# A change to a kernel

A Trainium2 kernel in raw Bass. Each change is traced through the code before it is run; then its result is given, and at the end why.

## The inputs

From the reference program:

~~~python
kernel_name = 'mk_macaron_d1_jaxref_r4_9fc58e'
_drawn_inputs = setup_inputs
def setup_inputs(seed: int=0):
    np.random.seed(seed)
    _w = jnp.asarray
    def _L0_attn_setup():
        import math
        import jax, jax.numpy as jnp
        import numpy as np
        N_HEAD = 16
        X_INT = -100.0
        Y_INT = 1.0
        POWER = 2
        DIVISOR = 1000.0
        def polymax(x):
            m = Y_INT / X_INT
            lin_cond = (x >= X_INT) & (x <= 0)
            x_lin = jnp.where(lin_cond, x, 0.0)
            lin = jnp.where(lin_cond, m * x_lin + Y_INT, 0.0)
            pos_cond = x > 0
            x_pos = jnp.where(pos_cond, x, 0.0)
            poly = jnp.where(pos_cond, x_pos ** POWER + Y_INT, 0.0)
            return (poly + lin) / DIVISOR
        key = jax.random.key(seed)
        k1, k2, k3 = jax.random.split(key, 3)
        B, T, C = (2, 512, 256)
        x = jax.random.normal(k1, (B, T, C), dtype=jnp.float32)
        W_attn = jax.random.normal(k2, (C, 3 * C), dtype=jnp.float32) * (1.0 / math.sqrt(C))
        W_proj = jax.random.normal(k3, (C, C), dtype=jnp.float32) * (1.0 / math.sqrt(C))
        return {'x': x, 'W_attn': W_attn, 'W_proj': W_proj}
    _L0_attn_in = _L0_attn_setup()
    def _L0_ffn_setup():
        import jax, jax.numpy as jnp
        import numpy as np
        key = jax.random.key(seed)
        k1, k2, k3, k4, k5 = jax.random.split(key, 5)
        d_in, d_out, r = (256, 256, 32)
        x = jax.random.normal(k1, (8, 2048, d_in), dtype=jnp.float32)
        W = jax.random.normal(k2, (d_out, d_in), dtype=jnp.float32) * (1.0 / np.sqrt(d_in))
        b = jax.random.normal(k3, (d_out,), dtype=jnp.float32) * 0.01
        V_r = jax.random.normal(k4, (d_in, r), dtype=jnp.float32) * (1.0 / np.sqrt(d_in))
        C = jax.random.normal(k5, (d_out, r), dtype=jnp.float32) * (1.0 / np.sqrt(r))
        return {'x': x, 'W': W, 'b': b, 'V_r': V_r, 'C': C}
    _L0_ffn_in = _L0_ffn_setup()
    _d = {'L0_attn_x': _L0_attn_in['x'], 'L0_attn_W_attn': _L0_attn_in['W_attn'], 'L0_attn_W_proj': _L0_attn_in['W_proj'], 'L0_ffn_W': _L0_ffn_in['W'], 'L0_ffn_b': _L0_ffn_in['b'], 'L0_ffn_V_r': _L0_ffn_in['V_r'], 'L0_ffn_C': _L0_ffn_in['C']}
    _x0 = _d['L0_attn_x']
    _d['L0_attn_x'] = jax.random.normal(jax.random.fold_in(jax.random.key(seed), 1), (4, 2048, 256), dtype=_x0.dtype)
    del _x0
    return _d
def setup_inputs(seed=0):
    import zlib
    import numpy as np
    out = dict(_drawn_inputs(seed))
    spreads = {}
    factors = {'L0_ffn_b': 6.456}
    for name, (base, spread) in spreads.items():
        noise = np.random.default_rng([zlib.crc32(name.encode()), seed]).standard_normal(out[name].shape)
        drawn = base * np.exp(spread * noise) if base else spread * noise
        out[name] = jnp.asarray(drawn.astype(out[name].dtype))
    for name, factor in factors.items():
        out[name] = (out[name] * factor).astype(out[name].dtype)
    return out
~~~

## The kernel

This version passes the check below. Parts that the changes do not touch are left out, as marked.

~~~python
from contextlib import ExitStack
from dataclasses import dataclass
import concourse.bass as bass
from concourse import mybir
F32 = mybir.dt.float32
BF16 = mybir.dt.bfloat16
ALU = mybir.AluOpType
ACT = mybir.ActivationFunctionType
AX = mybir.AxisListType
P = 128
BATCH, SEQ, DM = 4, 2048, 256
HEADS, HD = 16, 16
KC = DM // P
CH = 512
NB = CH // P
NCH = BATCH * SEQ // CH
CPB = SEQ // CH
QH = 4
QUADS = HEADS // QH
ITERS = BATCH * QUADS
RANK = 32
STRIP = 32
QD = QH * HD
QR = QD + 2
SPLITS = 3
PAIRS = [(0, 0), (0, 1), (0, 2), (1, 0), (1, 1), (2, 0)]
KROWS = len(PAIRS) * HD
EPS = 1e-5
SCALE = HD ** -0.5
X_INT = -100.0
SLOPE = 1.0 / X_INT
BOUND = 0.99 * -X_INT
DIVISOR = 1000.0
RISE = -SLOPE / 2
ONE = 1.0 - RISE * RISE
S_BUFS, RP_BUFS, L_BUFS = 2, 5, 5
LAG, SQUARE_LAG = 3, 1
TILES = []
# ... lines 39 to 42 left out
NT = len(TILES)
NHALF = 2 * NT
DIAG = [t for t, (c, kb, off) in enumerate(TILES) if kb >= NB * c]
FIRST = [min(t for t, x in enumerate(TILES) if x[0] == c) for c in range(CPB)]
LAST = [max(t for t, x in enumerate(TILES) if x[0] == c) for c in range(CPB)]
KEY_FIRST = [min(t for t, x in enumerate(TILES) if x[1] // NB == kc) for kc in range(CPB)]
KEY_LAST = [max(t for t, x in enumerate(TILES) if x[1] // NB == kc) for kc in range(CPB)]
OFF_DIAG = [t for t in range(NT) if t not in DIAG]
WHOLE = OFF_DIAG[3::4] + [t for t in DIAG if TILES[t][2] >= 2 * P]
def shared(T):
    return T % NT not in WHOLE
def act_raises(H):
    return shared(H // 2) and H % 2 == 1
def diag_index(T):
    return T // NT * len(DIAG) + DIAG.index(T % NT)
def diag_tile(D):
    return D // len(DIAG) * NT + DIAG[D % len(DIAG)]
def is_diag(T):
    return T % NT in DIAG
def diag_halves(H):
    return 2 * diag_index(H // 2) + H % 2 + 1
PIECES = {"z1T": 1, "z2T": 1, "z3T": 1, "qT": 2, "k": 4, "kT": 1, "state": 1, "v": 4, "ffn": 4, "out": 4, "proj": 4}
EMPTIER = {"z1T": "act", "z2T": "act", "z3T": "act", "qT": "act", "k": "act", "kT": "act", "v": "act",
           "state": "dve", "ffn": "dve", "out": "dve", "proj": "dve"}
COUNT = {"z1T": 2, "z2T": 2, "z3T": 2, "qT": 2, "k": 2, "kT": 2, "state": NB, "v": 2, "ffn": 2, "out": 2, "proj": 2}
A_FULL = {"z1T": (32, 34), "ffn": (38, 42), "z2T": (61, 63), "ln1": 8, "ln2": 45}
B_FULL = {"qT": (0, 6), "k": (8, 12), "v": (16, 20), "kT": (46, 52), "state": (48, 54, 56, 58)}
C_FULL = {"proj": (24, 28), "ln3": 32, "z3T": (65, 67), "out": (71, 75)}
A_FIRST = {"z1T": (12, 13), "ffn": (14, 18), "z2T": (34, 35), "ln1": 0, "ln2": 22}
A_EARLY = {"z1T": (12, 13), "ffn": (16, 20), "z2T": (38, 39), "ln1": 0, "ln2": 24}
B_EARLY = {"qT": (0, 2), "k": (4, 8), "kT": (14, 15), "v": (24, 28), "state": (32, 33, 34, 35)}
C_HALF = {"proj": (0, 6), "ln3": 10, "z3T": (24, 26), "out": (28, 34)}
C_LATE = {"proj": (0, 4), "ln3": 8, "z3T": (20, 21), "out": (22, 26)}
C_SHORT = {"proj": (0, 4), "ln3": 8, "z3T": (20, 21), "out": (22, 26)}
HALVES_AFTER = 28
AGGR, SCALES, ROOT, NORM, BIAS = NB, NB + 3, NB + 4, NB + 4, 2 * NB + 4
@dataclass(eq=False)
class Job:
    kind: str
# ... lines 82 to 87 left out
    def who(self):
        return EMPTIER[self.kind]
    @property
    def empty_at(self):
        return self.start + PIECES[self.kind] + (1 if self.who == "act" else -1)
class Order:
    def __init__(self):
        self.n = 0
        self.halves = {}
        self.jobs = []
        self.ln = {}
        self.places = {}
        self.next_half = 0
    def stage(self, chunk, at, table):
        for kind, starts in table.items():
            if kind.startswith("ln"):
                self.ln[kind, chunk] = at + starts
                continue
            for i, start in enumerate(starts):
                self.jobs.append(Job(kind, chunk, i, at + start))
    def put_halves(self, slots):
        for s in slots:
            assert s not in self.halves
            self.halves[s] = self.next_half
            self.next_half += 1
    def stretch(self, length, slots=()):
        self.put_halves([self.n + s for s in slots])
        at = self.n
        self.n += length
        return at
# ... lines 118 to 131 left out
        for (kind, chunk), at in self.ln.items():
            for step in range(BIAS + NB):
                self.steps.setdefault(at + step, []).append((kind, chunk, step))
    def made(self, kind, chunk, i):
        return self.place[kind, chunk, i].k + 1
    def emptied(self, kind, chunk, i):
        x = self.place[kind, chunk, i]
        return x.who, x.emptied
def spread(first, last, n):
    return [first + (last - first) * i // n for i in range(n)]
def order():
    o = Order()
    at = o.stretch(36)
    o.stage(0, at, A_FIRST)
    starts = []
    for c, length in enumerate((40, 40, 40, 44, 48)):
        at = o.stretch(length)
        o.stage(c, at, B_EARLY)
        o.stage(c + 1, at, A_EARLY)
        starts.append(at + HALVES_AFTER)
    starts[CPB] = o.n
    for c in range(CPB):
        o.put_halves(spread(starts[c], starts[c + 1], 2 * (LAST[c] + 1 - FIRST[c])))
    for n in range(1, ITERS):
        at = o.stretch(NHALF, range(NHALF))
# ... lines 157 to 181 left out
    o.values_slot = []
    for T in range(ITERS * NT):
# ... lines 184 to 187 left out
    for T in range(ITERS * NT):
# ... lines 189 to 192 left out
    o.lin, o.masked = {}, {}
    raised, squared = {"act": 0, "dve": 0}, {"act": 0, "pool": 0}
    lin, masked = {"act": 0, "dve": 0}, 0
    for T in range(ITERS * NT):
# ... lines 197 to 217 left out
ORDER = order()
EARLY = CPB + 1
def build(nc, x_in, w_attn, w_proj, ffn_w, ffn_b, ffn_v, ffn_c, out):
    ctx = ExitStack()
    with ctx:
        def sb(name, shape, dt=F32):
            return ctx.enter_context(nc.sbuf_tensor(name, shape, dt))
        def ps(name, shape, dt=F32):
            return ctx.enter_context(nc.psum_tensor(name, shape, dt))
        def sem(name):
            return ctx.enter_context(nc.semaphore(name))
# ... lines 229 to 231 left out
        x1_d = nc.dram_tensor("x1_scratch", [NCH * CH, DM], F32, kind="Internal").ap()
        part_d = nc.dram_tensor("part_scratch", [NCH, P, 2, KC, SPLITS, CH], BF16, kind="Internal").ap()
        qT_d = nc.dram_tensor("qT_scratch", [NCH, KC, P, CH], F32, kind="Internal").ap()
        v_d = nc.dram_tensor("v_scratch", [NCH, P, QUADS, NB, QD], F32, kind="Internal").ap()
        st_d = nc.dram_tensor("state_scratch", [BATCH, CPB * NB + 1, QR, HEADS * STRIP], F32, kind="Internal").ap()
        y_d = nc.dram_tensor("y_scratch", [DM, NCH * CH], F32, kind="Internal").ap()
# ... lines 238 to 242 left out
        smask = sb("smask", [QR, DM])
        slope_mask = sb("slope_mask", [P, 2, P])
        rise = sb("rise", [P, 1])
        qs = sb("qs", [KROWS, QH, SEQ], BF16)
        ks = sb("ks", [KROWS, QH, SEQ], BF16)
        vt = sb("vt", [P, SEQ // P, QD])
        qT = sb("qT", [QR, SEQ])
        st = sb("st", [QR, SEQ // P, QH * STRIP])
        rp = [sb(f"rp{i}", [P, QH, CH]) for i in range(RP_BUFS)]
        lin = [sb(f"lin{i}", [P, QH, P]) for i in range(L_BUFS)]
# ... lines 253 to 273 left out
        LNS = ("ln1", "ln2", "ln3")
        bnst = {k: sb(f"bnst_{k}", [P, NB, 6]) for k in LNS}
        mv = {k: sb(f"mv_{k}", [P, NB, 2]) for k in LNS}
        var = {k: sb(f"var_{k}", [P, NB]) for k in LNS}
        sd = {k: sb(f"sd_{k}", [P, NB]) for k in LNS}
        rstd = {k: sb(f"rstd_{k}", [P, NB]) for k in LNS}
        shift = {k: sb(f"shift_{k}", [P, NB]) for k in LNS}
# ... lines 281 to 287 left out
        y_ps = [ps(f"y_ps{i}", [P, CH]) for i in range(2)]
# ... lines 289 to 292 left out
        out_loaded = sem("out_loaded")
        ident_ready = sem("ident_ready")
        filled = sem("filled")
        first_q_stored = sem("first_q_stored")
        first_k_stored = sem("first_k_stored")
        const_ready = sem("const_ready")
        setup_pe = sem("setup_pe")
# ... lines 300 to 312 left out
        x2b_ready = sem("x2b_ready")
        stats_done = {k: sem(f"stats_{k}") for k in LNS}
        aggr_done = {k: sem(f"aggr_{k}") for k in LNS}
        var_done = {k: sem(f"var_done_{k}") for k in LNS}
        sd_done = {k: sem(f"sd_done_{k}") for k in LNS}
        rstd_done = {k: sem(f"rstd_done_{k}") for k in LNS}
        norm_ready = {k: sem(f"norm_ready_{k}") for k in LNS}
        z_ready = {k: sem(f"z_ready_{k}") for k in LNS}
# ... lines 321 to 325 left out
        qT_loaded = [sem(f"qT_loaded{c}") for c in range(CPB)]
        st_loaded = [sem(f"st_loaded{c}") for c in range(CPB)]
# ... lines 328 to 332 left out
        pv_done = sem("pv_done")
        y_copied = sem("y_copied")
# ... lines 335 to 346 left out
        low_added = sem("low_added")
        low_stored = sem("low_stored")
        waits_met = {e.engine: sem(f"waits_met_{i}") for i, e in enumerate((nc.gpsimd, nc.sync))}
        CONSTS, FILLED = 8, 4
        LOADS = len(PAIRS)
        BASE = 16
        def lows(eng, correct, slot):
            eng.wait_ge(bound_ready, 4)
            fine = eng.value_load(no_low[0:1, 0:1], min_val=0, max_val=1)
            with eng.If(fine < 1):
                with eng.Fori(0, ITERS) as n:
                    correct(n)
                for s in range(o.again, o.n):
                    slot(s)
                if eng == nc.sync:
                    eng.wait_ge(out_stored, 16 * 2 * NCH)
        def wait_alone(eng, signal, value):
            eng.wait_ge(signal, value)
            eng.sem_inc(waits_met[eng.engine], 1)
        def wait_emptied(eng, kind, chunk, i):
            who, value = o.emptied(kind, chunk, i)
            eng.wait_ge(emptied[who], value)
        def wait_raised(eng, H, v=1):
            who, value = o.raised[H]
            eng.wait_ge(raised[who], value - 1 + v)
        def wait_lin(eng, H, v=1):
            who, value = o.lin[H]
            eng.wait_ge(lin_done[who], value - 1 + v)
        def split(eng, b, i, step):
            if step == 0:
                wait_emptied(eng, "qT" if i < KC else "kT", b, i % KC)
                if i == 0 and b > 0:
                    eng.wait_ge(parts_stored, b * 16)
# ... lines 380 to 390 left out
        SPLIT = (1, 6, 6)
# ... lines 392 to 400 left out
        def _(sp):
# ... lines 402 to 411 left out
            def load_k(n, kc, where):
                b, g = n // QUADS, n % QUADS
                a = b * CPB + kc
                cols = slice(CH * kc, CH * kc + CH)
                for r, (_, k_part) in enumerate(PAIRS):
                    src = part_d[bass.ds(a, 1), bass.ds((g % 2) * QD, QD), 1, bass.ds(g // 2, 1), k_part, :]
                    sp.dma_start(ks[HD * r:HD * r + HD, :, cols],
                                 src.rearrange("o (u d) g t -> (o g d) u t", u=QH)).then_inc(where, 16)
            def load_v(n, kc, where):
                b, g = n // QUADS, n % QUADS
                a = b * CPB + kc
                sp.dma_start(vt[:, NB * kc:NB * kc + NB, :],
                             v_d[bass.ds(a, 1), :, bass.ds(g, 1), :, :].rearrange("o p g i d -> (o p) (g i) d")).then_inc(where, 16)
            def load_q(n, c, where):
                b, g = n // QUADS, n % QUADS
                a = b * CPB + c
                cols = slice(CH * c, CH * c + CH)
                for r, (q_part, _) in enumerate(PAIRS):
                    src = part_d[bass.ds(a, 1), bass.ds((g % 2) * QD, QD), 0, bass.ds(g // 2, 1), q_part, :]
                    sp.dma_start(qs[HD * r:HD * r + HD, :, cols],
                                 src.rearrange("o (u d) g t -> (o g d) u t", u=QH)).then_inc(where, 16)
            def load_qT(n, c, where):
                b, g = n // QUADS, n % QUADS
                a = b * CPB + c
                cols = slice(CH * c, CH * c + CH)
                sp.dma_start(qT[1:QD + 1, cols],
                             qT_d[bass.ds(a, 1), bass.ds(g // 2, 1), bass.ds((g % 2) * QD, QD), :]
                             .rearrange("o k p t -> (o k p) t")).then_inc(where, 16)
            def load_st(n, c, where):
                b, g = n // QUADS, n % QUADS
                sp.dma_start(st[:, NB * c:NB * c + NB, :],
                             st_d[bass.ds(b, 1), NB * c:NB * c + NB, :, bass.ds(g * QH * STRIP, QH * STRIP)]
                             .rearrange("o m r n -> (o r) m n")).then_inc(where, 16)
            def all_stored(chunks):
                sp.wait_ge(v_stored, chunks * 16)
                sp.wait_ge(qT_stored, chunks * 16)
                sp.wait_ge(parts_stored, chunks * 16)
                sp.wait_ge(st_stored, chunks * 16)
            def load_c(seq):
                c = seq % NCH
                b = c // CPB
                if seq < NCH:
                    last_window = (b * QUADS + QUADS - 1) * CPB + c % CPB
                    sp.wait_ge(y_stored[last_window % 2], (last_window // 2 + 1) * (16 * QH))
                    sp.wait_ge(x1_stored, (c + 1) * 16)
                if seq > 0:
                    wait_emptied(sp, "proj", seq - 1, 1)
                sp.dma_start(y_c[:], y_d[:, CH * c:CH * c + CH].rearrange("(k p) t -> p k t", p=P)).then_inc(c_loaded, 16)
                sp.dma_start(x1c[:], x1_d[CH * c:CH * c + CH, :].rearrange("(i p) d -> p i d", p=P)).then_inc(c_loaded, 16)
            def store_y(n, c):
                w = n * CPB + c
                sp.wait_ge(y_copied, w + 1)
                for h in range(QH):
                    sp.dma_start(y_d[(n % QUADS) * QD + h * HD:(n % QUADS) * QD + h * HD + HD,
                                     (n // QUADS) * SEQ + c * CH:(n // QUADS) * SEQ + c * CH + CH],
                                 y_sb[w % 2][STRIP * h:STRIP * h + HD, :]).then_inc(y_stored[w % 2], 16)
            at = {}
            def put(slot, what, *args):
                at.setdefault(slot, []).append((what, *args))
            for x in o.jobs:
# ... lines 472 to 495 left out
            for n in range(ITERS):
                for c in range(CPB):
                    at.setdefault(o.copy_slot[n * CPB + c] + 1, []).insert(0, ("y", n, c))
                    if n + 1 < ITERS:
                        put(o.half_slot[2 * (n * NT + LAST[c]) + 1] + 2, "q", n + 1, c)
                        put(o.values_slot[n * NT + KEY_LAST[c]] + 1, "k", n + 1, c)
            def slot(s):
                for what, *args in at.get(s, ()):
                    if what == "x1":
# ... lines 505 to 509 left out
                    if what == "qT":
                        b, = args
                        wait_emptied(sp, "qT", b, 1)
                        sp.dma_start(qT_d[b].rearrange("k p t -> p k t"), qkT[:, 0:KC, :]).then_inc(qT_stored, 16)
                    if what == "v":
# ... lines 515 to 531 left out
                    if what == "first q":
                        c, = args
                        cols = slice(CH * c, CH * c + CH)
                        if c == 0:
                            sp.wait_ge(filled, FILLED)
                        wait_emptied(sp, "qT", c, 0)
                        sp.dma_start(qT[1:QD + 1, cols], qkT[0:QD, 0, :]).then_inc(qT_loaded[c], 16)
                        sp.wait_ge(split_step, 12 * c + 3)
                        sp.dma_start(part_d[c, :, 0, 0], parts[:, 0, :, :]).then_inc(first_q_stored, 16)
# ... lines 541 to 557 left out
                    if what == "q":
                        n, c = args
                        all_stored(n // QUADS * CPB + c + 1)
                        sp.wait_ge(qk_done, 2 * (2 * ((n - 1) * NT + LAST[c]) + 2))
                        sp.wait_ge(pv_done, (n - 1) * NT + FIRST[c] + 1)
                        load_q(n, c, q_loaded[c])
                        load_qT(n, c, qT_loaded[c])
                        load_st(n, c, st_loaded[c])
                    if what == "k":
                        n, c = args
                        sp.wait_ge(pv_done, (n - 1) * NT + KEY_LAST[c] + 1)
                        load_k(n, c, k_loaded[c])
                        load_v(n, c, v_loaded[c])
# ... lines 571 to 582 left out
            def correct(n):
# ... lines 584 to 589 left out
                for c in range(CPB):
# ... lines 591 to 595 left out
                    for dram, rows in strips:
                        sp.dma_start(dram, y_sb[1][rows, :]).then_inc(low_stored, 16)
                    wait_alone(sp, low_stored, (n * CPB + (c + 1)) * (16 * QH))
            lows(sp, correct, slot)
        @block.gpsimd
        def _(pool):
            pool.memset(ident[:], 0.0).then_inc(ident_ready, 1)
            pool.wait_ge(ident_ready, 1)
            pool.affine_select(out=ident[:], in_=ident[:], compare_op=ALU.not_equal, fill=1.0, base=0,
                               pattern=[[-1, P]], channel_multiplier=1).then_inc(ident_ready, 1)
            pool.memset(smask[:], SLOPE).then_inc(const_ready, 1)
            pool.memset(slope_mask[:], SLOPE).then_inc(const_ready, 1)
            pool.memset(rise[:], RISE).then_inc(const_ready, 1)
            pool.wait_ge(const_ready, 3)
            pool.affine_select(out=slope_mask[:], in_=slope_mask[:], compare_op=ALU.is_ge, fill=0.0, base=0,
                               pattern=[[0, 2], [1, P]], channel_multiplier=-1).then_inc(const_ready, 1)
            pool.affine_select(out=smask[:], in_=smask[:], compare_op=ALU.is_ge, fill=0.0, base=-1,
                               pattern=[[0, QUADS], [-HD, QH], [0, HD]], channel_multiplier=1).then_inc(const_ready, 1)
            pool.wait_ge(const_ready, 5)
            pool.affine_select(out=smask[:], in_=smask[:], compare_op=ALU.is_ge, fill=0.0, base=HD,
                               pattern=[[0, QUADS], [HD, QH], [0, HD]], channel_multiplier=-1).then_inc(const_ready, 1)
            by_parity = smask[:].rearrange("p (g e d) -> p g e d", g=KC, e=2)
            for odd in range(2):
                pool.wait_ge(const_ready, 6 + odd)
                rows = by_parity[:, :, odd, :]
                pool.affine_select(out=rows, in_=rows, compare_op=ALU.not_equal, fill=ONE, base=-(QR - 1) * odd,
                                   pattern=[[0, KC], [0, QD]], channel_multiplier=1).then_inc(const_ready, 1)
            pool.wait_ge(bias_loaded, 16)
            pool.tensor_scalar(bias_half[:], bias_half[:], 0.5, 0.0, ALU.mult, ALU.add).then_inc(bias_loaded, 1)
            pool.wait_ge(bias_loaded, 17)
            def normalise(k, src, dst, chunk, i):
# ... lines 627 to 636 left out
                if i == NB - 1:
                    ins.then_inc(z_ready[k], 1)
            def add_bias(k, x, ready, chunk, i):
                if i == 0:
                    pool.wait_ge(z_ready[k], chunk + 1)
                ins = pool.tensor_tensor(x[:, i, :], x[:, i, :], bias_half[:], ALU.add)
                if i == NB - 1:
                    ins.then_inc(ready, 1)
            def mask(block, heads_in_it, fill=0.0):
                pool.affine_select(out=block, in_=block, compare_op=ALU.is_ge, fill=fill, base=0,
                                   pattern=[[0, heads_in_it], [1, P]], channel_multiplier=-1).then_inc(masked, 1)
            heads = st_new[:].rearrange("r m (h s) -> r m h s", h=HEADS)[:, :, :, 0:HD]
            def slot(s):
                H = o.halves.get(s)
                if H is not None and H % 2:
                    T = H // 2
                    off = TILES[T % NT][2]
                    buf = rp[T % RP_BUFS]
                    if is_diag(T) and shared(T):
                        wait_raised(pool, H)
                        mask(buf[:, 2:4, off:off + P], 2, -RISE)
                        wait_lin(pool, H)
                        mask(lin[diag_index(T) % L_BUFS][:, 2:4, :], 2)
                        wait_raised(pool, H - 1)
                        mask(buf[:, 0:2, off:off + P], 2)
                        pool.wait_ge(masked, o.masked[T] + 3)
                    elif is_diag(T):
                        wait_raised(pool, H)
                        mask(buf[:, :, off:off + P], QH)
                    if shared(T):
                        wait_raised(pool, H - 1)
                        half = buf[:, 0:2, off:CH]
                        pool.tensor_tensor(half, half, half, ALU.mult).then_inc(squared["pool"], 1)
                for k, chunk, step in o.steps.get(s, ()):
                    src, dst = {"ln1": (x_sb, z), "ln2": (x1, z), "ln3": (x2[chunk % 2], z3)}[k]
                    if 0 <= step - NORM < NB:
                        normalise(k, src, dst, chunk, step - NORM)
                    if 0 <= step - BIAS < NB and k != "ln2":
                        add_bias(k, src, xb_ready if k == "ln1" else x2b_ready, chunk, step - BIAS)
                for b, i, step in split_at.get(s, ()):
                    if b >= EARLY and step != 1:
                        split(pool, b, i, step)
                for x in o.empties.get(s - 1, ()):
                    if x.kind == "state":
                        b, i = x.chunk, x.i
                        wait_emptied(pool, "state", b, i)
                        if i == 0 and b > 0:
                            pool.wait_ge(st_stored, b * 16)
                        if i > 0 or b % CPB:
                            pool.wait_ge(st_added, b * NB + i)
                        add = st_add[i % 2][:].rearrange("r (h d) -> r h d", h=HEADS)
                        if i == 0 and b % CPB == 0:
                            if b == 0:
                                pool.wait_ge(st_zero, 16 * BATCH)
                            pool.tensor_copy(heads[:, 0], add).then_inc(st_added, 1)
                        else:
                            pool.tensor_tensor(heads[:, i], heads[:, (i - 1) % NB], add, ALU.add).then_inc(st_added, 1)
            for s in range(o.again):
                slot(s)
            def correct(n):
                for m, t in enumerate(DIAG):
                    for half in range(2):
                        off = TILES[t][2]
                        wait_alone(pool, low_ready, n * NHALF + (2 * t + half + 1))
                        buf = rp[1][:, 0:2, off:off + P]
                        pool.affine_select(out=buf, in_=buf, compare_op=ALU.is_ge, fill=0.0, base=0,
                                           pattern=[[0, 2], [1, P]], channel_multiplier=-1).then_inc(low_masked, 1)
            lows(pool, correct, slot)
        @block.scalar
        def _(act):
# ... lines 707 to 709 left out
            def empty_weights():
                for k in range(KC):
                    act.wait_ge(setup_pe, 2 + k)
                    nc.scalar.activation(w_ffn[:, k, :], y_ps[k][:, 0:DM], ACT.Copy, scale=0.5).then_inc(setup_act, 1)
                act.wait_ge(const_ready, CONSTS)
                act.wait_ge(filled, FILLED)
# ... lines 716 to 745 left out
            def copy_y(n, c):
                w = n * CPB + c
                act.wait_ge(pv_done, n * NT + LAST[c] + 1)
                if w >= 2:
                    act.wait_ge(y_stored[w % 2], (w // 2) * (16 * QH))
                nc.scalar.activation(y_sb[w % 2][:], y_ps[w % 2][:], ACT.Copy).then_inc(y_copied, 1)
            def slot(s):
                for x in o.empties.get(s, ()):
                    if x.who == "act":
                        empty(x)
                H = o.halves.get(s)
                if H is not None and act_raises(H):
                    T = H // 2
                    off = TILES[T % NT][2]
                    if T >= RP_BUFS:
                        act.wait_ge(pv_done, T - RP_BUFS + 1)
                    for v in range(2):
                        act.wait_ge(qk_done, 2 * H + v + 1)
                        nc.scalar.activation(rp[T % RP_BUFS][:, 2 + v, off:CH], score[H % S_BUFS][:, v, off:CH],
                                             ACT.Relu).then_inc(raised["act"], 1)
                        if is_diag(T):
                            D = diag_index(T)
                            if D >= L_BUFS:
                                act.wait_ge(pv_done, diag_tile(D - L_BUFS) + 1)
                            nc.scalar.activation(lin[D % L_BUFS][:, 2 + v, :], score[H % S_BUFS][:, v, off:off + P],
                                                 ACT.Copy, scale=SLOPE, bias=ONE).then_inc(lin_done["act"], 1)
                for T in o.squares.get(s, ()):
                    off = TILES[T % NT][2]
                    if is_diag(T):
                        act.wait_ge(masked, o.masked[T] + 1)
                    if shared(T):
                        wait_raised(act, 2 * T + 1)
                        part = rp[T % RP_BUFS][:, 2:4, off:CH]
                        nc.scalar.activation(part, part, ACT.Square, bias=rise[:]).then_inc(squared["act"], 1)
                    else:
                        wait_raised(act, 2 * T + 1)
                        whole = rp[T % RP_BUFS][:, :, off:CH]
                        nc.scalar.activation(whole, whole, ACT.Square).then_inc(squared["act"], 1)
                for b, i, step in split_at.get(s, ()):
                    if b >= EARLY and step == 1:
                        split(act, b, i, 1)
                for n, c in o.copies.get(s, ()):
                    copy_y(n, c)
                for k, chunk, step in o.steps.get(s, ()):
                    if step == ROOT:
                        act.wait_ge(var_done[k], chunk + 1)
                        nc.scalar.activation(sd[k][:], var[k][:], ACT.Sqrt).then_inc(sd_done[k], 1)
            for s in range(o.again):
                if s == o.place["z1T", 0, 0].empty_at:
                    empty_weights()
                slot(s)
            lows(act, lambda n: None, slot)
        @block.vector
        def _(dve):
            dve.sem_inc(low_added, BASE)
            nc.vector.memset(st_new[:], 0.0).then_inc(filled, 1)
            nc.vector.memset(k_sb[:], 1.0).then_inc(filled, 1)
            nc.vector.memset(qT[:], 1.0).then_inc(filled, 1)
            nc.vector.memset(y_sb[0][:], 0.0).then_inc(filled, 1)
            def aggregate(k, chunk):
                dve.wait_ge(stats_done[k], (chunk + 1) * NB)
                for i in range(NB):
                    nc.vector.bn_aggr(mv[k][:, i, :], bnst[k][:, i, :]).then_inc(aggr_done[k], 1)
                dve.wait_ge(aggr_done[k], (chunk + 1) * NB)
                nc.vector.tensor_scalar(var[k][:], mv[k][:, :, 1], EPS, None, ALU.add).then_inc(var_done[k], 1)
            def scales(k, chunk):
                dve.wait_ge(sd_done[k], chunk + 1)
                if chunk > 0:
                    dve.wait_ge(z_ready[k], chunk)
                nc.vector.reciprocal(rstd[k][:], sd[k][:]).then_inc(rstd_done[k], 1)
                dve.wait_ge(rstd_done[k], chunk + 1)
                nc.vector.scalar_tensor_tensor(shift[k][:], mv[k][:, :, 0], -1.0, rstd[k][:], ALU.mult, ALU.mult).then_inc(norm_ready[k], 1)
            def empty(x):
                kind, a, i, src = x.kind, x.chunk, x.i, bank[x.k % 2]
# ... lines 820 to 822 left out
                if kind == "ffn":
                    if i == 0:
                        dve.wait_ge(xb_ready, a + 1)
                        if a > 0:
                            dve.wait_ge(x1_stored, a * 16)
                    nc.vector.tensor_tensor(x1[:, 2 * i:2 * i + 2, :], two, x_sb[:, 2 * i:2 * i + 2, :], ALU.add).then_inc(done, 1)
                if kind == "proj":
                    if i == 0:
# ... lines 831 to 833 left out
                    nc.vector.scalar_tensor_tensor(x2[a % 2][:, 2 * i:2 * i + 2, :], two, 1.0 / DIVISOR, x1c[:, 2 * i:2 * i + 2, :],
                                                   ALU.mult, ALU.add).then_inc(done, 1)
                if kind == "out":
                    if i == 0:
                        dve.wait_ge(x2b_ready, a + 1)
                    nc.vector.tensor_tensor(x2[a % 2][:, 2 * i:2 * i + 2, :], two, x2[a % 2][:, 2 * i:2 * i + 2, :], ALU.add).then_inc(done, 1)
                if kind == "state":
                    if a * NB + i >= 2:
                        dve.wait_ge(st_added, a * NB + i - 1)
                    nc.vector.tensor_tensor(st_add[i % 2][:], src[0:QR, 0:DM], smask[:], ALU.mult).then_inc(done, 1)
            def slot(s):
                for x in o.empties.get(s, ()):
                    if x.who == "dve":
                        empty(x)
                H = o.halves.get(s)
                if H is not None and not act_raises(H):
                    T, u = H // 2, H % 2
                    off = TILES[T % NT][2]
                    if u == 0 and T >= RP_BUFS:
                        dve.wait_ge(pv_done, T - RP_BUFS + 1)
                    for v in range(2):
                        dve.wait_ge(qk_done, 2 * H + v + 1)
                        nc.vector.tensor_scalar(rp[T % RP_BUFS][:, 2 * u + v, off:CH], score[H % S_BUFS][:, v, off:CH],
                                                0.0, RISE, ALU.max, ALU.add).then_inc(raised["dve"], 1)
                        if is_diag(T):
                            D = diag_index(T)
                            if u == 0 and D >= L_BUFS:
                                dve.wait_ge(pv_done, diag_tile(D - L_BUFS) + 1)
                            nc.vector.scalar_tensor_tensor(lin[D % L_BUFS][:, 2 * u + v, :], score[H % S_BUFS][:, v, off:off + P],
                                                           ONE / SLOPE, slope_mask[:, 0, :], ALU.add, ALU.mult).then_inc(lin_done["dve"], 1)
                for x in o.empties.get(s - 1, ()):
                    if x.kind in ("qT", "kT"):
                        j = x.i if x.kind == "qT" else KC + x.i
                        wait_emptied(dve, x.kind, x.chunk, x.i)
                        nc.vector.tensor_reduce(qk_max[:, x.chunk, j:j + 1], qkT[:, j, :],
                                                AX.X, ALU.max, apply_absolute_value=True).then_inc(bounded, 1)
                for b, i, step in split_at.get(s, ()):
                    if b < EARLY:
                        split(dve, b, i, step)
                for k, chunk, step in o.steps.get(s, ()):
                    x = {"ln1": x_sb, "ln2": x1, "ln3": x2[chunk % 2]}[k]
                    if step == 0:
                        if k == "ln1":
                            dve.wait_ge(x_loaded, (chunk + 1) * 16)
                        else:
                            wait_emptied(dve, "ffn" if k == "ln2" else "proj", chunk, 1)
                    if 0 <= step < NB:
                        nc.vector.bn_stats(bnst[k][:, step, :], x[:, step, :]).then_inc(stats_done[k], 1)
                    if step == AGGR:
                        aggregate(k, chunk)
                    if step == SCALES:
                        scales(k, chunk)
            for s in range(o.again):
                if s == o.place["z1T", 0, 0].empty_at:
                    dve.wait_ge(const_ready, CONSTS)
                slot(s)
            dve.wait_ge(bounded, NCH * 2 * KC)
            nc.vector.tensor_reduce(qk_top[:], qk_max[:].rearrange("p c g -> p g c"), AX.X, ALU.max).then_inc(bound_ready, 1)
            dve.wait_ge(bound_ready, 1)
            nc.vector.tensor_tensor(qk_prod[:], qk_top[:, 0:KC], qk_top[:, KC:2 * KC], ALU.mult).then_inc(bound_step, 1)
            dve.wait_ge(bound_transposed, 1)
            nc.vector.tensor_reduce(head_bound[:], bank[0][0:1, 0:DM].rearrange("p (h d) -> p h d", h=HEADS), AX.X, ALU.add).then_inc(bound_ready, 1)
            dve.wait_ge(bound_ready, 2)
            nc.vector.tensor_reduce(bound[:], head_bound[:], AX.X, ALU.max).then_inc(bound_ready, 1)
            dve.wait_ge(bound_ready, 3)
            nc.vector.tensor_scalar(no_low[:], bound[:], BOUND, None, ALU.is_lt).then_inc(bound_ready, 1)
            def correct(n):
                for h in range(NHALF):
# ... lines 902 to 904 left out
                    dve.wait_ge(low_scored, n * NHALF + (h + 1))
                    nc.vector.tensor_scalar(line, sc, -SLOPE, -1.0, ALU.mult, ALU.add).then_inc(low_line, 1)
                    dve.wait_ge(low_line, n * NHALF + (h + 1))
                    nc.vector.scalar_tensor_tensor(rp[1][:, 0:2, off:CH], sc, X_INT, line,
                                                   ALU.is_lt, ALU.mult).then_inc(low_ready, 1)
                    if h == 2 * LAST[c] + 1:
                        dve.wait_ge(low_summed, n * CPB + (c + 1))
                        dve.wait_ge(low_y_loaded, (n * CPB + (c + 1)) * (16 * QH))
                        nc.vector.tensor_tensor(y_sb[1][:], y_ps[0][:], y_sb[0][:], ALU.add).then_inc(low_added, 1)
            lows(dve, correct, slot)
        @block.tensor
        def _(pe):
            def mm(*args, start=True, stop=True):
                return nc.tensor.matmul(*args, start=start, stop=stop, skip_group_check=True)
            def strips(dst, w, src, start=True, stop=True):
                for j in range(0, w.shape[-1], STRIP):
                    part = slice(j, min(j + STRIP, w.shape[-1]))
                    ins = mm(dst[part], w[:, part], src, start=start, stop=stop)
                return ins
# ... lines 924 to 927 left out
                ins = nc.tensor.transpose(score[0][0:32, 0, DM + P * k:DM + P * k + P], c_in[:, k, :], ident[:])
            ins.then_inc(setup_pe, 1)
            pe.wait_ge(setup_act, 2)
            for k in range(KC):
                for j in range(KC):
                    dst = y_ps[k][:, P * j:P * j + P]
                    mm(dst, w_in[:, j, P * k:P * k + P], ident[:], start=True, stop=False)
                    ins = mm(dst, vrT[:, P * k:P * k + P], cT[:, P * j:P * j + P], start=False, stop=True)
                ins.then_inc(setup_pe, 1)
            def transposes(dst, src, i):
                for blk in range(NB):
                    ins = nc.tensor.transpose(dst[:, P * blk:P * blk + P], src[:, blk, P * i:P * i + P], ident[:])
                return ins
            def job(x, piece):
# ... lines 942 to 948 left out
                if kind in ("z1T", "z2T", "z3T"):
                    name = {"z1T": "ln1", "z2T": "ln2", "z3T": "ln3"}[kind]
                    if first:
                        pe.wait_ge(z_ready[name], a + 1)
                    ins = transposes(dst, z3 if kind == "z3T" else z, i)
                if kind in ("ffn", "out", "proj", "v", "k"):
# ... lines 955 to 1002 left out
            def values(T):
# ... lines 1004 to 1006 left out
                y = y_ps[w % 2]
                if t == KEY_FIRST[kb // NB]:
                    pe.wait_ge(v_loaded[kb // NB], (n + 1) * 16)
                if t == FIRST[c]:
                    pe.wait_ge(qT_loaded[c], (n + 1) * 16)
                    pe.wait_ge(st_loaded[c], (n + 1) * 16)
                    if w >= 2:
                        pe.wait_ge(y_copied, w - 1)
                    for m in range(NB):
                        strips(y[:, P * m:P * m + P], st[:, NB * c + m, :], qT[:, CH * c + P * m:CH * c + P * m + P],
                               start=m == 0, stop=False)
                if t in DIAG:
                    wait_lin(pe, 2 * T)
                    wait_lin(pe, 2 * T + 1)
# ... lines 1021 to 1024 left out
                        pe.wait_ge(squared[who], value)
                for head in range(QH):
                    ins = mm(y[STRIP * head:STRIP * head + HD, off:CH], vt[:, kb, HD * head:HD * head + HD],
                             rp[T % RP_BUFS][:, head, off:CH], start=False, stop=t == LAST[c])
                if t in DIAG:
                    for head in range(QH):
                        ins = mm(y[STRIP * head:STRIP * head + HD, off:off + P], vt[:, kb, HD * head:HD * head + HD],
                                 lin[diag_index(T) % L_BUFS][:, head, :], start=False, stop=t == LAST[c])
                ins.then_inc(pv_done, 1)
            def slot(s):
                if s in o.halves:
                    score_half(o.halves[s])
                if s in o.values:
                    values(o.values[s])
                for x, piece in o.pieces.get(s, ()):
                    job(x, piece)
# ... lines 1041 to 1043 left out
            for who in ("act", "dve"):
                pe.wait_ge(emptied[who], sum(x.who == who and x.chunk < NCH for x in o.jobs))
            for g in range(KC):
                ins = nc.tensor.transpose(bank[0][0:1, P * g:P * g + P], qk_prod[:, g:g + 1], ident[:])
# ... lines 1048 to 1070 left out
_INS = ['L0_attn_x', 'L0_attn_W_attn', 'L0_attn_W_proj', 'L0_ffn_W', 'L0_ffn_b', 'L0_ffn_V_r', 'L0_ffn_C']
_OUTS = [((BATCH, SEQ, DM), 'float32')]
def kernel(**inputs):
# ... lines 1074 to 1078 left out
    arrays, args = {}, []
    for name in _INS:
        a = _np.ascontiguousarray(inputs[name])
        arrays[f"in_{name}_dram"] = a
        args.append(nc.dram_tensor(f"in_{name}_dram", a.shape, _mybir.dt.from_np(a.dtype), kind="ExternalInput").ap())
    for i, (shape, dtype) in enumerate(_OUTS):
        dt = _mybir.dt.from_np(_np.dtype(dtype))
        args.append(nc.dram_tensor(f"out_{i}_dram", shape, dt, kind="ExternalOutput").ap())
# ... lines 1087 to 1090 left out
~~~

## The check

Each version is built for the chip and then run in the instruction-level simulator with its race detector on. The run must end, and the outputs must be finite and agree with the reference within bounds. A version can fail by a data race, a semaphore race, a deadlock, NaN or inf, wrong values, a read of memory that it has not written, or a refusal by the build. The simulator fills memory that was never written with NaN and refuses most reads of bytes that still belong to an earlier tile.

## Change 1, to the kernel above

~~~diff
--- before.py
+++ after.py
@@ -74,8 +74,9 @@
 C_HALF = {"proj": (0, 6), "ln3": 10, "z3T": (24, 26), "out": (28, 34)}
 C_LATE = {"proj": (0, 4), "ln3": 8, "z3T": (20, 21), "out": (22, 26)}
 C_SHORT = {"proj": (0, 4), "ln3": 8, "z3T": (20, 21), "out": (22, 26)}
-HALVES_AFTER = 28
-AGGR, SCALES, ROOT, NORM, BIAS = NB, NB + 3, NB + 4, NB + 4, 2 * NB + 4
+HALVES_AFTER = (28, 28, 28, 28)
+LENGTHS = (36, 40, 40, 40, 44, 48)
+AGGR, SCALES, ROOT, NORM, BIAS = NB, NB + 4, NB + 2, NB + 5, 2 * NB + 5
 @dataclass(eq=False)
 class Job:
     kind: str
@@ -141,15 +142,16 @@
     return [first + (last - first) * i // n for i in range(n)]
 def order():
     o = Order()
-    at = o.stretch(36)
+    at = o.stretch(LENGTHS[0])
     o.stage(0, at, A_FIRST)
     starts = []
-    for c, length in enumerate((40, 40, 40, 44, 48)):
+    for c, length in enumerate(LENGTHS[1:]):
         at = o.stretch(length)
         o.stage(c, at, B_EARLY)
         o.stage(c + 1, at, A_EARLY)
-        starts.append(at + HALVES_AFTER)
-    starts[CPB] = o.n
+        if c < CPB:
+            starts.append(at + HALVES_AFTER[c])
+    starts.append(o.n)
     for c in range(CPB):
         o.put_halves(spread(starts[c], starts[c + 1], 2 * (LAST[c] + 1 - FIRST[c])))
     for n in range(1, ITERS):
@@ -243,6 +245,7 @@
         smask = sb("smask", [QR, DM])
         slope_mask = sb("slope_mask", [P, 2, P])
         rise = sb("rise", [P, 1])
+        eps = sb("eps", [P, 1])
         qs = sb("qs", [KROWS, QH, SEQ], BF16)
         ks = sb("ks", [KROWS, QH, SEQ], BF16)
         vt = sb("vt", [P, SEQ // P, QD])
@@ -274,7 +277,6 @@
         LNS = ("ln1", "ln2", "ln3")
         bnst = {k: sb(f"bnst_{k}", [P, NB, 6]) for k in LNS}
         mv = {k: sb(f"mv_{k}", [P, NB, 2]) for k in LNS}
-        var = {k: sb(f"var_{k}", [P, NB]) for k in LNS}
         sd = {k: sb(f"sd_{k}", [P, NB]) for k in LNS}
         rstd = {k: sb(f"rstd_{k}", [P, NB]) for k in LNS}
         shift = {k: sb(f"shift_{k}", [P, NB]) for k in LNS}
@@ -293,6 +295,7 @@
         out_loaded = sem("out_loaded")
         ident_ready = sem("ident_ready")
         filled = sem("filled")
+        y_cleared = sem("y_cleared")
         first_q_stored = sem("first_q_stored")
         first_k_stored = sem("first_k_stored")
         const_ready = sem("const_ready")
@@ -313,7 +316,6 @@
         x2b_ready = sem("x2b_ready")
         stats_done = {k: sem(f"stats_{k}") for k in LNS}
         aggr_done = {k: sem(f"aggr_{k}") for k in LNS}
-        var_done = {k: sem(f"var_done_{k}") for k in LNS}
         sd_done = {k: sem(f"sd_done_{k}") for k in LNS}
         rstd_done = {k: sem(f"rstd_done_{k}") for k in LNS}
         norm_ready = {k: sem(f"norm_ready_{k}") for k in LNS}
@@ -347,7 +349,7 @@
         low_added = sem("low_added")
         low_stored = sem("low_stored")
         waits_met = {e.engine: sem(f"waits_met_{i}") for i, e in enumerate((nc.gpsimd, nc.sync))}
-        CONSTS, FILLED = 8, 4
+        CONSTS, FILLED = 9, 4
         LOADS = len(PAIRS)
         BASE = 16
         def lows(eng, correct, slot):
@@ -606,17 +608,18 @@
             pool.memset(smask[:], SLOPE).then_inc(const_ready, 1)
             pool.memset(slope_mask[:], SLOPE).then_inc(const_ready, 1)
             pool.memset(rise[:], RISE).then_inc(const_ready, 1)
-            pool.wait_ge(const_ready, 3)
+            pool.memset(eps[:], EPS).then_inc(const_ready, 1)
+            pool.wait_ge(const_ready, 4)
             pool.affine_select(out=slope_mask[:], in_=slope_mask[:], compare_op=ALU.is_ge, fill=0.0, base=0,
                                pattern=[[0, 2], [1, P]], channel_multiplier=-1).then_inc(const_ready, 1)
             pool.affine_select(out=smask[:], in_=smask[:], compare_op=ALU.is_ge, fill=0.0, base=-1,
                                pattern=[[0, QUADS], [-HD, QH], [0, HD]], channel_multiplier=1).then_inc(const_ready, 1)
-            pool.wait_ge(const_ready, 5)
+            pool.wait_ge(const_ready, 6)
             pool.affine_select(out=smask[:], in_=smask[:], compare_op=ALU.is_ge, fill=0.0, base=HD,
                                pattern=[[0, QUADS], [HD, QH], [0, HD]], channel_multiplier=-1).then_inc(const_ready, 1)
             by_parity = smask[:].rearrange("p (g e d) -> p g e d", g=KC, e=2)
             for odd in range(2):
-                pool.wait_ge(const_ready, 6 + odd)
+                pool.wait_ge(const_ready, 7 + odd)
                 rows = by_parity[:, :, odd, :]
                 pool.affine_select(out=rows, in_=rows, compare_op=ALU.not_equal, fill=ONE, base=-(QR - 1) * odd,
                                    pattern=[[0, KC], [0, QD]], channel_multiplier=1).then_inc(const_ready, 1)
@@ -788,8 +791,8 @@
                     copy_y(n, c)
                 for k, chunk, step in o.steps.get(s, ()):
                     if step == ROOT:
-                        act.wait_ge(var_done[k], chunk + 1)
-                        nc.scalar.activation(sd[k][:], var[k][:], ACT.Sqrt).then_inc(sd_done[k], 1)
+                        act.wait_ge(aggr_done[k], (chunk + 1) * NB)
+                        nc.scalar.activation(sd[k][:], mv[k][:, :, 1], ACT.Sqrt, bias=eps[:]).then_inc(sd_done[k], 1)
             for s in range(o.again):
                 if s == o.place["z1T", 0, 0].empty_at:
                     empty_weights()
@@ -798,20 +801,20 @@
         @block.vector
         def _(dve):
             dve.sem_inc(low_added, BASE)
+            for k in range(KC):
+                nc.vector.memset(y_ps[k][:], 0.0).then_inc(y_cleared, 1)
             nc.vector.memset(st_new[:], 0.0).then_inc(filled, 1)
             nc.vector.memset(k_sb[:], 1.0).then_inc(filled, 1)
             nc.vector.memset(qT[:], 1.0).then_inc(filled, 1)
             nc.vector.memset(y_sb[0][:], 0.0).then_inc(filled, 1)
             def aggregate(k, chunk):
                 dve.wait_ge(stats_done[k], (chunk + 1) * NB)
+                if chunk > 0:
+                    dve.wait_ge(z_ready[k], chunk)
                 for i in range(NB):
                     nc.vector.bn_aggr(mv[k][:, i, :], bnst[k][:, i, :]).then_inc(aggr_done[k], 1)
-                dve.wait_ge(aggr_done[k], (chunk + 1) * NB)
-                nc.vector.tensor_scalar(var[k][:], mv[k][:, :, 1], EPS, None, ALU.add).then_inc(var_done[k], 1)
             def scales(k, chunk):
                 dve.wait_ge(sd_done[k], chunk + 1)
-                if chunk > 0:
-                    dve.wait_ge(z_ready[k], chunk)
                 nc.vector.reciprocal(rstd[k][:], sd[k][:]).then_inc(rstd_done[k], 1)
                 dve.wait_ge(rstd_done[k], chunk + 1)
                 nc.vector.scalar_tensor_tensor(shift[k][:], mv[k][:, :, 0], -1.0, rstd[k][:], ALU.mult, ALU.mult).then_inc(norm_ready[k], 1)
@@ -928,6 +931,7 @@
                 ins = nc.tensor.transpose(score[0][0:32, 0, DM + P * k:DM + P * k + P], c_in[:, k, :], ident[:])
             ins.then_inc(setup_pe, 1)
             pe.wait_ge(setup_act, 2)
+            pe.wait_ge(y_cleared, KC)
             for k in range(KC):
                 for j in range(KC):
                     dst = y_ps[k][:, P * j:P * j + P]
@@ -1007,14 +1011,8 @@
                 y = y_ps[w % 2]
                 if t == KEY_FIRST[kb // NB]:
                     pe.wait_ge(v_loaded[kb // NB], (n + 1) * 16)
-                if t == FIRST[c]:
-                    pe.wait_ge(qT_loaded[c], (n + 1) * 16)
-                    pe.wait_ge(st_loaded[c], (n + 1) * 16)
-                    if w >= 2:
-                        pe.wait_ge(y_copied, w - 1)
-                    for m in range(NB):
-                        strips(y[:, P * m:P * m + P], st[:, NB * c + m, :], qT[:, CH * c + P * m:CH * c + P * m + P],
-                               start=m == 0, stop=False)
+                if t == FIRST[c] and w >= 2:
+                    pe.wait_ge(y_copied, w - 1)
                 if t in DIAG:
                     wait_lin(pe, 2 * T)
                     wait_lin(pe, 2 * T + 1)
@@ -1025,11 +1023,19 @@
                         pe.wait_ge(squared[who], value)
                 for head in range(QH):
                     ins = mm(y[STRIP * head:STRIP * head + HD, off:CH], vt[:, kb, HD * head:HD * head + HD],
-                             rp[T % RP_BUFS][:, head, off:CH], start=False, stop=t == LAST[c])
+                             rp[T % RP_BUFS][:, head, off:CH], start=t == FIRST[c], stop=False)
                 if t in DIAG:
                     for head in range(QH):
                         ins = mm(y[STRIP * head:STRIP * head + HD, off:off + P], vt[:, kb, HD * head:HD * head + HD],
-                                 lin[diag_index(T) % L_BUFS][:, head, :], start=False, stop=t == LAST[c])
+                                 lin[diag_index(T) % L_BUFS][:, head, :], start=False, stop=False)
+                if t == LAST[c]:
+                    pe.wait_ge(qT_loaded[c], (n + 1) * 16)
+                    pe.wait_ge(st_loaded[c], (n + 1) * 16)
+                    for m in range(NB):
+                        for head in range(QH):
+                            ins = mm(y[STRIP * head:STRIP * head + HD, P * m:P * m + P],
+                                     st[:, NB * c + m, STRIP * head:STRIP * head + HD],
+                                     qT[:, CH * c + P * m:CH * c + P * m + P], start=False, stop=m == NB - 1)
                 ins.then_inc(pv_done, 1)
             def slot(s):
                 if s in o.halves:
~~~

### Trace

1. The hunks, in order.
- `HALVES_AFTER` becomes a tuple and `LENGTHS` appears. `SCALES`, `ROOT`, `NORM` and `BIAS` become 8, 6, 9 and 13 (NB = 4, AGGR = 4).
- `order()` reads those tuples; `starts` is built by append.
- `eps` [P,1] is added in SBUF, and `var` with `var_done` is removed.
- `y_cleared` is added and `CONSTS` goes from 8 to 9.
- GpSimd adds a memset of `eps` counted in `const_ready`; its waits move up by one.
- ScalarE's `Sqrt` waits `aggr_done` and reads `mv[k][:, :, 1]` with `bias=eps[:]`.
- VectorE memsets both `y_ps` banks. `aggregate` takes the `z_ready` wait and loses its `aggr_done` wait and the add of EPS.
- TensorE waits `y_cleared`. In `values`, the `st` x `qT` matmuls and their two load waits move from `FIRST[c]` to `LAST[c]`, and the start flag goes to the first value matmuls.

2. Schedule lists. `LENGTHS[1:]` is (40, 40, 40, 44, 48), as before. The old loop appended five starts and overwrote entry 4 with `o.n`. The new one appends four, for c < 4, and then `o.n`. The lists are equal, so only the layer-norm step numbers move.

3. Counts of `const_ready`. Four memsets give 4, and the two selects give 6. The third select waits 6 and gives 7. The parity loop waits 7 and 8 and ends at 9, equal to `CONSTS`. The waits `4`, `6` and `7 + odd` each name the full count issued so far, so no other increment can meet them early. These counts agree.

4. Who orders the write of `eps` before its first read? The writer is `pool.memset(eps[:], EPS).then_inc(const_ready, 1)`. The first reader is the `Sqrt` of ln1, chunk 0. `A_FIRST` has `"ln1": 0` and `order()` stages it at slot 0, so step `ROOT` = 6 lands in slot 6.
ScalarE's printed wait on `const_ready` is inside `empty_weights()`, called when `s == o.place["z1T", 0, 0].empty_at`. With z1T starting at 12, one piece and the ScalarE offset of 1, that is about slot 14. It comes after slot 6 in ScalarE's program.

5. Does `aggr_done` carry the order instead? It is raised by VectorE's `bn_aggr`, which follows `stats_done`, which follows `x_loaded`, a DMA count. VectorE's own wait on `CONSTS` also sits at z1T's `empty_at`, later than this aggregation. GpSimd's earlier signal `ident_ready` comes before the memset of `eps`, so an order through the identity and TensorE does not cover it either. The Trainium skill's overview states that the engines run in parallel and meet only through semaphores. On the printed lines nothing orders the write of `eps` with the read at slot 6. Three lines at the head of the ScalarE block are left out, and they are not touched by the diff. This is an open finding: an unordered write and read of `eps`.

6. The rest of the layer-norm hunk. In `aggregate`, `z_ready[k]` at `chunk` precedes the overwrite of `mv`. The earlier readers of `mv` are the `Sqrt` and the `shift` instruction. `shift` raises `norm_ready` and follows the `Sqrt` through `sd_done`. `normalise` is partly left out, but it ends in `z_ready`. `rstd` and `shift` are rewritten in `scales`, which follows `aggregate` in the same queue and so follows the same wait.
Does losing the `aggr_done` wait expose `bnst` to the next chunk's `bn_stats`? `scales` waits `sd_done`, which needs `aggr_done` at `(chunk + 1) * NB`, so all four `bn_aggr` have completed by then. ROOT at 6 precedes SCALES at 8, and NORM at 9 follows. This closes.

7. The cleared banks. VectorE may write fp32 to PSUM, and `y_ps` is fp32. TensorE waits `y_cleared` at KC = 2 before it writes `y_ps` for the weights. The memsets are first in VectorE's queue, after a semaphore increment, so no cycle forms. `copy_y` reads all 128 partitions, and rows 16 to 31 of each strip are no longer written by matmuls; the memset supplies finite bytes there. Closed.

8. The start flags. Each of the four heads writes rows `STRIP * head` to `+HD`, one quadrant each. By the Trainium skill's PSUM page, the first matmul clears bits over the whole bank on the quadrants it writes. At `t == FIRST[c]`, four starts clear four different quadrants. Everything after uses `start=False`, with `lin` and state matmuls adding where bits are set. Reuse of the bank is still held by `y_copied, w - 1`. The state weights slice `STRIP * head` to `+HD` takes the 16 columns that the old strip held first. Arithmetic agrees.

9. When may `qT` and `st` be overwritten? TensorE now reads `st[:, NB * c + m, ...]` and `qT[:, CH * c + P * m ...]` at `t == LAST[c]`, before that tile's `pv_done`. The writer is SP's "q" entry: it waits `qk_done` for the halves of `LAST[c]` and `sp.wait_ge(pv_done, (n - 1) * NT + FIRST[c] + 1)`, then runs `load_qT(n, c, ...)` and `load_st(n, c, ...)`. The diff leaves that entry alone.

10. By hand for n = 1, c = 0. The pv wait is `FIRST[0] + 1`, that is, one value tile. Chunk 0 should have four key blocks (the tile list is left out), so `LAST[0]` is a later tile than `FIRST[0]`. The old code read both buffers at `FIRST[0]`, so this wait covered it. Now the reads come after value tiles up to `LAST[0]`.
The `qk_done` wait needs only the scores of `LAST[0]`. Its value matmuls come later, after raising, masking and squaring (`LAG` = 3). So the DMA may write columns 0 to 511 of `qT`, rows 1 to 64, and the four `st` blocks while TensorE has yet to read them for n = 0.

11. Could an earlier wait in SP's order close this? `store_y` for the same window waits `y_copied`, which follows `LAST[c]`. It is placed at `copy_slot + 1`, after the values slot, while "q" is placed at the half's slot plus 2. The slot rule is partly left out, but the value matmul trails by `LAG`, so "q" precedes `store_y`. The "k" entries ahead of "q" wait `KEY_LAST` of tiles at earlier slots and do not name this one. A middle trip, n = 5, c = 3, has the same shape with the chunk's full run of tiles between `FIRST` and `LAST`; at n = 15, the last, no next load follows. The suspicion is followed to a failure for every n from 1 to 15.

12. Weighing. Two unordered pairs stand: the `eps` read in slot 6, met earliest, and the `qT`/`st` reload against TensorE's reads at `LAST[c]`, which recurs at each iteration. Neither depends on values, and a race detector judges such pairs by order, not by timing. If neither were flagged, reloaded state would give wrong values. The forecast is a data race.

Verdict before the run: it fails with a data race (chance of passing: 4 in 100).

### Result

The version failed with a data race.

~~~text
RaceCondition: Single-core race (core 0)
READ(eps) without proper synchronization with prior op WRITE(eps) which is Pool instruction #11, but this READ is only synchronized with Pool instructions through #7.
Prior Instruction I-2635 :  PL Memset out=[dt.float32@eps_set:[[1, 128], [1, 1]]] mode=Const constant=925353388  update:S[const_ready]++1
Current Instruction I-6137 : ACT Activation wait:S[aggr_ln1]>=4 out=[dt.float32@sd_ln1_set:[[4, 128], [1, 4]]] in=[dt.float32@mv_ln1_set+1:[[8, 128], [2, 4]], dt.float32@eps_set:[[1, 128], [1, 1]], 1, 0] func=ActivationFunctionType.Sqrt  update:S[sd_done_ln1]++1
~~~

## Trying a fix

Step 5 found this: PL Memset, Pool #11, writes `eps` and raises `const_ready`, while the ACT `Sqrt` waits only `aggr_ln1` >= 4 and knows Pool only through #7. ScalarE needs `const_ready` at 4 first. Steps 9 and 10 give the `qT`/`st` reload, mended too.

~~~diff
--- before.py
+++ after.py
@@ -501,4 +501,5 @@
                     if n + 1 < ITERS:
                         put(o.half_slot[2 * (n * NT + LAST[c]) + 1] + 2, "q", n + 1, c)
+                        put(o.values_slot[n * NT + LAST[c]] + 2, "qT and st", n + 1, c)
                         put(o.values_slot[n * NT + KEY_LAST[c]] + 1, "k", n + 1, c)
             def slot(s):
@@ -562,6 +563,8 @@
                         all_stored(n // QUADS * CPB + c + 1)
                         sp.wait_ge(qk_done, 2 * (2 * ((n - 1) * NT + LAST[c]) + 2))
-                        sp.wait_ge(pv_done, (n - 1) * NT + FIRST[c] + 1)
                         load_q(n, c, q_loaded[c])
+                    if what == "qT and st":
+                        n, c = args
+                        sp.wait_ge(pv_done, (n - 1) * NT + LAST[c] + 1)
                         load_qT(n, c, qT_loaded[c])
                         load_st(n, c, st_loaded[c])
@@ -794,4 +797,5 @@
                         act.wait_ge(aggr_done[k], (chunk + 1) * NB)
                         nc.scalar.activation(sd[k][:], mv[k][:, :, 1], ACT.Sqrt, bias=eps[:]).then_inc(sd_done[k], 1)
+            act.wait_ge(const_ready, 4)
             for s in range(o.again):
                 if s == o.place["z1T", 0, 0].empty_at:
~~~

Count 4 includes the `eps` memset, and the selects that raise `const_ready` further come after a wait for those four. The `qT`/`st` loads now wait for the last reader's `pv_done`, in an entry after the values slot and after "q", whose `all_stored` still covers them; `load_q` keeps `qk_done`. The later place avoids holding SP through `LAG`. The risks are slot rules in left-out lines and a fault that the first one hid. Chance of passing: 80 in 100.

The patched version passed the check.

The pass confirms that the combined patch is clean in this check; the patched version was not run on a chip. It cures the fault of the message. The `qT`/`st` move was not tested alone, so it does not prove that the reload was a fault, and its entry's place after "q" rests on left-out slot rules. The patch keeps the change whole. What it gives up is that ScalarE may no longer enter its slots before the four memsets.

## Why change 1 failed

The deciding rule, from the Trainium skill's overview, is that engines are ordered only through semaphores. At this first read `aggr_done` reaches back to VectorE and the input load, not to GpSimd's later memsets. The first kernel had no such buffer: EPS was an immediate of VectorE's add. The chip has no order here either: a late memset would give the `Sqrt` a stale bias. Whether timing hides it is not run.

The trace in hindsight. The forecast was right. Steps 4 and 5 decided it, and the message names that pair.

Step 7 is false in "are no longer written by matmuls": the setup matmuls into `y_ps[k][:, P * j:P * j + P]` write all 128 rows of columns 0 to 255; the memset alone covers columns 256 to 511 there.

Steps 10 and 11 rest on the left-out tile list and slot rules, including "tiles at earlier slots" for `KEY_LAST`.

The second suspicion, the reload of `qT` and `st` after `FIRST[c]`, follows only if those left-out rules are as the trace supposes. The failing run stopped before it, and the patched version mended it together with `eps`, so no run shows it alone.

To carry over. When an immediate becomes a constant buffer, check that, by the first read, the reader's semaphore chain reaches the very instruction that fills the buffer. Here the chain reached Pool only through #7, the fill was #11, and the printed wait on the constants came after the read.
